# A change to a kernel

A Trainium2 kernel in Tile for eight cores. Each change is traced through the code before it is run; then its result is given, and at the end why.

## The inputs

From the reference program:

~~~python
kernel_name = 'mk_hybrid_d1_jaxref_r8_86414c'
~~~

The reference program's inputs, by name, type and shape, before any split over the cores:

~~~text
L0_attn_a_x: bfloat16 [4, 1024, 256]
L0_attn_a_q_w: bfloat16 [256, 256]
L0_attn_a_q_b: bfloat16 [256]
L0_attn_a_k_w: bfloat16 [256, 256]
L0_attn_a_k_b: bfloat16 [256]
L0_attn_a_v_w: bfloat16 [256, 256]
L0_attn_a_v_b: bfloat16 [256]
L0_attn_a_o_w: bfloat16 [256, 256]
L0_attn_a_o_b: bfloat16 [256]
L0_attn_b_Wq: bfloat16 [256, 256]
L0_attn_b_bq: bfloat16 [256]
L0_attn_b_Wk: bfloat16 [256, 256]
L0_attn_b_bk: bfloat16 [256]
L0_attn_b_Wv: bfloat16 [256, 256]
L0_attn_b_bv: bfloat16 [256]
L0_attn_b_Wo: bfloat16 [256, 256]
L0_attn_b_bo: bfloat16 [256]
L0_ffn_sw1: bfloat16 [2, 256, 176]
L0_ffn_sb1: bfloat16 [2, 176]
L0_ffn_sw2: bfloat16 [2, 176, 256]
L0_ffn_sb2: bfloat16 [2, 256]
L0_ffn_rw1: bfloat16 [32, 256, 176]
L0_ffn_rb1: bfloat16 [32, 176]
L0_ffn_rw2: bfloat16 [32, 176, 256]
L0_ffn_rb2: bfloat16 [32, 256]
L0_ffn_router_w: bfloat16 [256, 32]
L0_ffn_router_b: bfloat16 [32]
~~~

## The kernel

This version passes the check below.

~~~python
import numpy as np
import ml_dtypes
import concourse.bass as bass
import concourse.tile as tile
from concourse import mybir
BF = mybir.dt.bfloat16
F32 = mybir.dt.float32
AF = mybir.ActivationFunctionType
OP = mybir.AluOpType
AX = mybir.AxisListType
NT = 44
GROUPS = ((0,), (1,), (2,), (3,))
ORDER = tuple((L, g) for L in range(2) for g in range(len(GROUPS)))
NEG = -1.0e30
BIG = 3.0e38
def input_shard_spec():
    return {"L0_attn_a_x": (("core_a", "core_b"), None, None)}
class Slots:
    def __init__(self):
        self.t = 0
        self.work = {}
        self.ready = {}
        self.busy_m = False
        self.f_until = 0
        self.p_until = 0
        self.pool_until = 0
    def at(self, dt, ph, fn):
        self.work.setdefault(self.t + dt, {}).setdefault(ph, []).append(fn)
    def mark(self, key, dt):
        self.ready[key] = self.t + dt
    def ok(self, key):
        return self.ready.get(key, 1 << 30) <= self.t
    def drive(self, procs, until=1 << 30):
        idle = 0
        while (procs or self.work) and self.t < until:
            for p in list(procs):
                try:
                    next(p)
                except StopIteration:
                    procs.remove(p)
            cur = self.work.get(self.t, {})
            idle = 0 if cur else idle + 1
            assert idle < 100, "no progress"
            for ph in range(8):
                for fn in cur.get(ph, ()):
                    fn()
            self.work.pop(self.t, None)
            self.t += 1
def _consts():
    bf = ml_dtypes.bfloat16
    loc = np.arange(512)
    half, r = loc // 64, loc % 64
    kk = np.arange(128)
    maskb = np.where(kk[None, :] <= kk[:, None], 0.0, NEG).astype(np.float32)
    feac = np.zeros((2, 16, 4, 2, 128), np.float32)
    fear = np.zeros((2, 16, 512), np.float32)
    for c in range(2):
        own = 128 * half + 64 * c + r
        par = 128 * half + 64 * (1 - c) + r
        lim_own = half
        lim_par = half + (1 if c == 0 else 0)
        for s, (key, lim) in enumerate(((own, lim_own), (par, lim_par))):
            k4 = key.reshape(4, 128)
            feac[c, 0, :, s, :] = (k4 // 256) * 256
            feac[c, 1, :, s, :] = k4 % 256
            for i in range(1, 9):
                feac[c, 1 + i, :, s, :] = lim.reshape(4, 128) == i
        fear[c, 0] = -((own // 256) * 256)
        fear[c, 1] = -(own % 256)
        for i in range(1, 9):
            fear[c, 1 + i] = np.where(half < i, NEG, 0.0)
    fsel = np.zeros((16, 2, 2, 128), np.float32)
    for hh in range(4):
        for f in range(10):
            for L in range(2):
                if f >= 2:
                    fsel[f, L, :, 32 * hh + 19 + f] = 1.0
                elif L == 0:
                    fsel[f, L, 0, 32 * hh + 16 + f] = 1.0
                    fsel[f, L, 1, 32 * hh + 18 + f] = 1.0
    cst = np.zeros((128, 4), np.float32)
    for hh in range(4):
        cst[32 * hh + 18 : 32 * hh + 21, 0] = 1.0
        cst[32 * hh + 16 : 32 * hh + 18, 1] = 1.0
        cst[32 * hh + 20, 2] = 1.0
    ident = np.eye(128, dtype=np.float32)
    bsel = np.zeros((128, 2, 128), np.float32)
    for p in range(128):
        bsel[p, p // 64, 32 * ((p % 64) // 16) + p % 16] = 1.0
    sel = np.zeros((128, 128), np.float32)
    for p in range(128):
        sel[p // 4, p] = 1.0
    return dict(
        maskqk=maskb.astype(bf),
        maskkq=np.ascontiguousarray(maskb.T).astype(bf),
        feac=feac.reshape(2, 16, 1024).astype(bf),
        fear=fear.astype(bf),
        fsel=fsel.reshape(16, 512).astype(bf),
        cst=cst,
        ident=ident.astype(bf),
        sel=sel.astype(bf),
        bsel=bsel.reshape(128, 256).astype(bf),
    )
def kernel(tc, ins, outs):
    nc = tc.nc
    out = outs[0]
    K = _consts()
    dr = {k: nc.inline_tensor(v, name="cst_" + k) for k, v in K.items()}
    pid_sp = nc.sync.partition_id()
    c_sp = pid_sp % 2
    pid_v = nc.vector.partition_id()
    from contextlib import ExitStack
    with ExitStack() as st:
        W = st.enter_context(tc.sbuf_pool(name="w", bufs=1))
        P = st.enter_context(tc.sbuf_pool(name="p", bufs=1))
        WK = st.enter_context(tc.sbuf_pool(name="wk", bufs=2))
        HP = st.enter_context(tc.sbuf_pool(name="hp", bufs=8))
        PS = st.enter_context(tc.psum_pool(name="ps", bufs=2))
        PM = st.enter_context(tc.psum_pool(name="pm", bufs=2))
        PE2 = st.enter_context(tc.psum_pool(name="pe2", bufs=2))
        PY = st.enter_context(tc.psum_pool(name="py", bufs=1))
        PO = st.enter_context(tc.psum_pool(name="po", bufs=1))
        def ps(shape, dt=F32):
            return PS.tile(shape, dt, name="s", tag="s")
        xv = ins["L0_attn_a_x"][0].rearrange("(m h s r) d -> s h r m d", m=4, h=2, s=2, r=64)
        NG = range(len(GROUPS))
        n_of = [len(ms) for ms in GROUPS]
        xa = [P.tile([128, 4, 256], BF, name=f"xa{s}") for s in range(2)]
        xb = [[xa[s][:, GROUPS[g][0] : GROUPS[g][0] + n_of[g], :] for s in range(2)] for g in NG]
        def xload(m0, m1):
            for s in range(2):
                idx = c_sp if s == 0 else 1 - c_sp
                if m1 - m0 == 1:
                    nc.sync.dma_start(out=xa[s][:, m0, :], in_=xv[bass.ds(idx, 1), :, :, m0, :][0])
                    continue
                for h in range(2):
                    nc.sync.dma_start(
                        out=xa[s][64 * h : 64 * h + 64, m0:m1, :],
                        in_=xv[bass.ds(idx, 1), h, :, m0:m1, :][0],
                    )
        def const(name, shape, dt, dyn=False, eng=None):
            t = W.tile(shape, dt, name="k_" + name)
            src = dr[name][bass.ds(c_sp, 1), :, :][0] if dyn else dr[name][:, :]
            (eng or nc.sync).dma_start(out=t[:], in_=src)
            return t
        I = lambda n: ins["L0_" + n]
        def wload(name, eng, perm=False):
            t = W.tile([128, 2, 256], BF, name="raw_" + name)
            pat = "(p k) c -> p k c" if perm else "(k p) c -> p k c"
            eng.dma_start(out=t[:], in_=I(name)[:, :].rearrange(pat, p=128))
            return t
        def bcast_load(ap, n, name):
            t = W.tile([128, n], BF, name=name)
            nc.sync.dma_start(out=t[:], in_=ap.unsqueeze(0).broadcast_to([128, n]))
            return t
        pads = {}
        for n in ("WCa", "WRa", "WCb", "WRb"):
            pads[n] = W.tile([128, 2, 4, 4, 32], BF, name=n)
        feac = W.tile([128, 1024], BF, name="feac")
        fear = W.tile([128, 512], BF, name="fear")
        fsel = W.tile([128, 512], BF, name="fsel")
        for t in (fsel, feac, fear):
            nc.vector.memset(t[:], 0.0)
        raw = {}
        warm = W.tile([128, 4], F32, name="warm")
        xload(0, 1)
        ident = const("ident", [128, 128], BF, eng=nc.scalar)
        for n in ("attn_a_q_w", "attn_a_k_w", "attn_a_v_w"):
            raw[n] = wload(n, nc.scalar)
        cst = const("cst", [128, 4], F32)
        bsel = const("bsel", [128, 256], BF)
        bb = W.tile([128, 4, 2], BF, name="bb")
        for i, n in enumerate(("attn_a_q_b", "attn_a_k_b", "attn_b_bk", "attn_b_bq")):
            nc.sync.dma_start(out=bb[:, i, :], in_=I(n)[:].rearrange("(k p) -> p k", p=128))
        nc.sync.dma_start(out=fsel[0:16, :], in_=dr["fsel"][:, :])
        nc.sync.dma_start(out=feac[0:16, :], in_=dr["feac"][bass.ds(c_sp, 1), :, :][0])
        nc.sync.dma_start(out=fear[0:16, :], in_=dr["fear"][bass.ds(c_sp, 1), :, :][0])
        nhalf = W.tile([128, 4], F32, name="nhalf")
        nc.gpsimd.memset(nhalf[:], -0.5)
        for n in ("WCa", "WRa"):
            nc.gpsimd.memset(pads[n][:], 0.0)
        nc.vector.memset(warm[:], 0.0)
        nc.scalar.activation(warm[:], warm[:], AF.Exp)
        maskqk = const("maskqk", [128, 128], BF)
        xload(1, 4)
        biasp = W.tile([128, 4, 4], F32, name="biasp")
        def mkbias():
            bp = ps([128, 2, 4, 2])
            for gg in range(2):
                nc.tensor.matmul(
                    bp[:, gg], bsel[:, 128 * gg : 128 * gg + 128], bb[:].rearrange("p i k -> p (i k)"),
                    start=(gg == 0), stop=True, skip_group_check=True,
                )
            bo = biasp[:].rearrange("p i (k gg) -> p gg i k", gg=2)
            for i, (sc, col) in enumerate(((0.25, 0), (1.0, 1), (0.25, 2), (1.0, 3))):
                nc.vector.tensor_scalar(
                    out=bo[:, :, i], in0=bp[:, :, i], scalar1=sc, scalar2=cst[:, col : col + 1], op0=OP.mult, op1=OP.add
                )
        maskkq = const("maskkq", [128, 128], BF)
        raw["attn_a_o_w"] = wload("attn_a_o_w", nc.sync)
        rw = W.tile([128, 2, 32], BF, name="rw")
        nc.sync.dma_start(out=rw[:], in_=I("ffn_router_w")[:, :].rearrange("(p k) c -> p k c", p=128))
        sel = const("sel", [128, 128], BF)
        vbc = W.tile([128, 2, 2], BF, name="vbc")
        for i, n in enumerate(("attn_a_v_b", "attn_b_bv")):
            nc.sync.dma_start(out=vbc[:, i, :], in_=I(n)[:].rearrange("(k p) -> p k", p=128))
        obb = [bcast_load(I("attn_a_o_b")[:], 256, "oba"), bcast_load(I("attn_b_bo")[:], 256, "obb")]
        W1 = W.tile([128, 2, 32, 176], BF, name="W1")
        W1f = W1[:].rearrange("p k e h -> p k (e h)")
        def W1R(t):
            return 128, lambda k: W1f[:, k, t : t + 44 * 127 + 1 : 44]
        W1s = W.tile([128, 2, 2, 176], BF, name="W1s")
        W2 = W.tile([128, NT, 256], BF, name="W2")
        W2s = W.tile([128, 3, 256], BF, name="W2s")
        B2 = W.tile([34, 256], BF, name="B2")
        nc.sync.dma_start(out=W1s[:], in_=I("ffn_sw1")[:, :, :].rearrange("e (p k) h -> p e k h", p=128))
        nc.sync.dma_start(out=W2s[:, 0:2, :], in_=I("ffn_sw2")[:, 0:128, :].rearrange("e p d -> p e d"))
        for e in range(2):
            nc.sync.dma_start(out=W2s[48 * e : 48 * e + 48, 2, :], in_=I("ffn_sw2")[e, 128:176, :])
        w0s = W.tile([128, 2, 176], BF, name="w0s")
        w0r = W.tile([128, 32], BF, name="w0r")
        w0 = W.tile([128, 32, 176], BF, name="w0")
        nc.sync.dma_start(out=w0s[:], in_=I("ffn_sw1")[:, 0, :].unsqueeze(0).broadcast_to([128, 2, 176]))
        nc.sync.dma_start(out=w0r[:], in_=I("ffn_router_w")[0, :].unsqueeze(0).broadcast_to([128, 32]))
        nc.sync.dma_start(out=B2[0:32, :], in_=I("ffn_rb2")[:, :])
        nc.sync.dma_start(out=B2[32:34, :], in_=I("ffn_sb2")[:, :])
        W1r = W.tile([128, 32, 2, 176], BF, name="W1r")
        for q in range(4):
            nc.sync.dma_start(
                out=W1r[:, 8 * q : 8 * q + 8, :, :].rearrange("p e k h -> p e (k h)"),
                in_=I("ffn_rw1")[8 * q : 8 * q + 8, :, :].rearrange("e (p k) h -> p e (k h)", p=128),
            )
            nc.sync.dma_start(
                out=w0[:, 8 * q : 8 * q + 8, :],
                in_=I("ffn_rw1")[8 * q : 8 * q + 8, 0, :].unsqueeze(0).broadcast_to([128, 8, 176]),
            )
        w2v = I("ffn_rw2")[:, :, :].rearrange("e h d -> (e h) d").rearrange("(p t) d -> p t d", t=NT)
        def load2():
            for tq in range(4):
                nc.sync.dma_start(out=W2[:, 11 * tq : 11 * tq + 11, :], in_=w2v[:, 11 * tq : 11 * tq + 11, :])
            for n in ("attn_b_Wq", "attn_b_Wk", "attn_b_Wv"):
                raw[n] = wload(n, nc.sync, perm=True)
            raw["attn_b_Wo"] = wload("attn_b_Wo", nc.sync)
        def transpose_w(n, perm=True):
            tps = ps([128, 2, 256], BF)
            for k in range(2):
                for o in range(2):
                    src = raw[n][:, o, k::2] if perm else raw[n][:, o, 128 * k : 128 * k + 128]
                    nc.tensor.transpose(tps[:, k, 128 * o : 128 * o + 128], src, ident[:])
            return tps
        def padded(src, scale, name, eng):
            t = pads[name]
            if name[2] == "b":
                nc.gpsimd.memset(t[:], 0.0)
            if eng is nc.scalar:
                for k in range(2):
                    nc.scalar.activation(
                        t[:, k, :, :, 0:16].rearrange("p g h d -> p (g h) d"),
                        src[:, k, :].rearrange("p (c d) -> p c d", d=16), AF.Copy, scale=scale,
                    )
                return t
            for k in range(2):
                (eng or nc.vector).tensor_scalar(
                    out=t[:, k, :, :, 0:16].rearrange("p g h d -> p (g h) d"),
                    in0=src[:, k, :].rearrange("p (c d) -> p c d", d=16),
                    scalar1=scale, scalar2=None, op0=OP.mult,
                )
            return t
        def plain(src, name):
            t = W.tile([128, 2, 256], BF, name=name)
            nc.scalar.copy(t[:], src[:])
            return t
        WC, WR, WV, WO = [None, None], [None, None], [None, None], [None, None]
        eps = 1e-5
        S = Slots()
        def ln_a(tiles):
            n = len(tiles)
            mv = WK.tile([128, n, 2], F32, name=f"mv{n}", bufs=3)
            for i, t in enumerate(tiles):
                bs = WK.tile([128, 6], F32, name="bs")
                nc.vector.bn_stats(out=bs[:], in_=t)
                nc.vector.bn_aggr(out=mv[:, i, :], in_=bs[:])
            rs = WK.tile([128, n], F32, name=f"rs{n}", bufs=3)
            nc.gpsimd.tensor_scalar(out=rs[:], in0=mv[:, :, 1], scalar1=eps, scalar2=0.0, op0=OP.add, op1=OP.add)
            nc.gpsimd.tensor_tensor(out=rs[:], in0=rs[:], in1=nhalf[:, 0:n], op=OP.pow)
            return mv, rs
        def ln_b(tiles, mvrs, one=False):
            mv, rs = mvrs
            xns = []
            for i, t in enumerate(tiles):
                xn = WK.tile([128, 256], BF, name="xn", bufs=6)
                nc.vector.tensor_scalar(
                    out=xn[:], in0=t, scalar1=mv[:, i, 0:1], scalar2=rs[:, i : i + 1],
                    op0=OP.subtract, op1=OP.mult,
                )
                if one:
                    nc.vector.memset(xn[:, 0:1], 1.0)
                xns.append(xn)
            return xns
        def ln_stats(tiles, one=False):
            return ln_b(tiles, ln_a(tiles), one)
        def fill(cnt):
            if S.f_until >= S.t + 5:
                return
            t = ps([128, 512])
            for _ in range(cnt):
                nc.tensor.matmul(t[:], ident[:], feac[:, 0:512], start=True, stop=True, skip_group_check=True)
        def ln_turn(xns, dst, copy=None):
            for i, xn in enumerate(xns):
                tp = ps([128, 2, 128], BF)
                for k in range(2):
                    nc.tensor.transpose(tp[:, k, :], xn[:, k::2], ident[:])
                (copy or nc.vector.tensor_copy)(dst[:, :, 128 * i : 128 * i + 128], tp[:])
        def ln_slots(tiles, dst, d, one=False):
            box = []
            S.at(0, 5, lambda: box.extend(ln_stats(tiles, one)))
            S.at(d, 5, lambda: ln_turn(box, dst))
        RT = [P.tile([128, 4, 4, 128], BF, name=f"RT{L}") for L in range(2)]
        CT = [P.tile([128, 4, 4, 2, 128], BF, name=f"CT{L}") for L in range(2)]
        V = [P.tile([128, 4, 2, 16, 17], BF, name=f"V{L}") for L in range(2)]
        NM = [P.tile([128, 4, 32], BF, name=f"NM{i}") for i in range(4)]
        nmi = [0]
        def proj_qd(L, g, qd, xO, xP):
            m0, n = GROUPS[g][0], n_of[g]
            crp = ps([128, 384])
            cpf = crp[:, 0:256]
            cp = cpf.rearrange("p (m s k) -> p m s k", m=n, s=2)
            rp = crp[:, 256:384]
            for k in range(2):
                for s, xs in enumerate((xO, xP)):
                    nc.tensor.matmul(
                        cp[:, :, s, :], WC[L][:, k, qd, :, :].rearrange("p h d -> p (h d)"), xs[:, k, :],
                        start=(k == 0 and s == 0), stop=(k == 1), skip_group_check=True,
                    )
            nc.tensor.matmul(
                cpf, fsel[:, 256 * L : 256 * L + 128], feac[:, 256 * m0 : 256 * (m0 + n)],
                start=False, stop=True, skip_group_check=True,
            )
            for k in range(2):
                nc.tensor.matmul(
                    rp, WR[L][:, k, qd, :, :].rearrange("p h d -> p (h d)"), xO[:, k, :],
                    start=False, stop=False, skip_group_check=True,
                )
            nc.tensor.matmul(
                rp, fsel[:, 256 * L + 128 : 256 * L + 256], fear[:, 128 * m0 : 128 * (m0 + n)], start=False, stop=True,
                skip_group_check=True,
            )
            nc.scalar.activation(
                CT[L][:, qd, m0 : m0 + n].rearrange("p m s k -> p (m s k)"), cpf,
                AF.Identity, bias=biasp[:, 2 * L, qd : qd + 1],
            )
            nc.scalar.activation(
                RT[L][:, qd, m0 : m0 + n, :].rearrange("p m q -> p (m q)"), rp,
                AF.Identity, bias=biasp[:, 2 * L + 1, qd : qd + 1],
            )
        def proj_v(L, g, i, xO, xP):
            m = GROUPS[g][i]
            vp = ps([128, 2, 256])
            for s, xs in enumerate((xO, xP)):
                for k in range(2):
                    nc.tensor.matmul(
                        vp[:, s, :], xs[:, k, 128 * i : 128 * i + 128], WV[L][:, k, :],
                        start=(s == 0 and k == 0), stop=(k == 1), skip_group_check=True,
                    )
            nc.scalar.copy(
                V[L][:, m, :, :, 0:16].rearrange("p s h d -> p (s h) d"),
                vp[:].rearrange("p s (h d) -> p (s h) d", d=16),
            )
        def project(L, g, xO, xP):
            for qd in range(4):
                S.at(0, 5, lambda qd=qd: proj_qd(L, g, qd, xO, xP))
                S.mark(("proj", L, g, qd), 1)
                S.p_until = S.t + 2
                yield
                if qd == 0:
                    for i in range(n_of[g]):
                        S.at(0, 5, lambda i=i: proj_v(L, g, i, xO, xP))
                        S.mark(("v", L, g), 1)
                        yield
        RM = {}
        mcount, ecount = [0], [0]
        def mbank():
            mcount[0] += 1
            if S.t >= S.f_until and mcount[0] % 3 == 0:
                return PY.tile([128, 512], F32, name="y", tag="y")
            return PM.tile([128, 512], F32, name="m", tag="m")
        def ebank():
            ecount[0] += 1
            if S.t >= S.f_until and S.t >= S.p_until and ecount[0] % 3 == 0:
                return ps([128, 512])
            return PE2.tile([128, 512], F32, name="e", tag="e")
        def max_pair(L, g, qd, m, ch, pair, box):
            nch = 1 if m < 2 else 2
            ncols = min(256 * (m + 1) - 512 * ch, 512)
            hs = (2 * pair, 2 * pair + 1)
            tiles = {}
            def mms():
                for hh in hs:
                    tiles[hh] = mbank()
                    nc.tensor.matmul(
                        tiles[hh][:, 0:ncols],
                        RT[L][32 * hh : 32 * hh + 32, qd, m, :],
                        CT[L][32 * hh : 32 * hh + 32, qd, 2 * ch : 2 * ch + ncols // 256].rearrange("p m s k -> p (m s k)"),
                        start=True, stop=True, skip_group_check=True,
                    )
            def red():
                if "mx" not in box:
                    box["mx"] = WK.tile([128, 4, nch], F32, name=f"mx{nch}", bufs=4)
                for hh in hs:
                    if ch == nch - 1:
                        nc.tensor.matmul(
                            tiles[hh][:, ncols - 256 : ncols - 128], ident[:], maskqk[:],
                            start=False, stop=True, skip_group_check=True,
                        )
                for hh in hs:
                    nc.vector.tensor_reduce(
                        out=box["mx"][:, hh, ch : ch + 1], in_=tiles[hh][:, 0:ncols], axis=AX.X, op=OP.max
                    )
            S.at(0, 0, mms)
            S.at(0, 1, red)
        def max_done(L, g, qd, i, box):
            m = GROUPS[g][i]
            def neg():
                nm = NM[nmi[0] % 4]
                nmi[0] += 1
                box["nm"] = nm
                mx = box["mx"]
                if m < 2:
                    nc.vector.tensor_scalar(
                        out=nm[:, :, 20], in0=mx[:, :, 0], scalar1=-1.0, scalar2=None, op0=OP.mult
                    )
                else:
                    nc.vector.tensor_reduce(out=nm[:, :, 20], in_=mx[:], axis=AX.X, op=OP.max, negate=True)
            def turn():
                if i == 0:
                    RM[L, g, qd] = WK.tile([128, 256], BF, name="rm", bufs=4)
                tp = ps([128, 128], BF)
                nc.tensor.transpose(tp[:], box["nm"][:].rearrange("p h d -> p (h d)"), ident[:])
                nc.vector.tensor_tensor(
                    out=RM[L, g, qd][:, 128 * i : 128 * i + 128], in0=RT[L][:, qd, m, :], in1=tp[:], op=OP.add
                )
            S.at(0, 1, neg)
            S.at(1, 5, turn)
        def proc_max():
            for L, g in ORDER:
                for qd in range(4):
                    while not S.ok(("proj", L, g, qd)):
                        S.busy_m = False
                        yield
                    S.busy_m = True
                    for i, m in enumerate(GROUPS[g]):
                        box = {}
                        nch = 1 if m < 2 else 2
                        for ch in range(nch):
                            for j in range(2):
                                max_pair(L, g, qd, m, ch, S.t % 2, box)
                                if ch == nch - 1 and j == 1:
                                    max_done(L, g, qd, i, box)
                                    if i == n_of[g] - 1:
                                        S.mark(("rm", L, g, qd), 2)
                                yield
            S.busy_m = False
        def exp_units(g):
            ms = GROUPS[g]
            units, cur, used = [], [], 0
            for km in range(ms[-1] + 1):
                i0 = next(i for i, m in enumerate(ms) if m >= km)
                nq = 128 * (len(ms) - i0)
                if used + 2 * nq > 512:
                    units.append(cur)
                    cur, used = [], 0
                cur.append((km, i0, nq, used))
                used += 2 * nq
            units.append(cur)
            return units
        def exp_pair(L, g, qd, unit, pair, ob):
            ms = GROUPS[g]
            hs = (2 * pair, 2 * pair + 1)
            total = unit[-1][3] + 2 * unit[-1][2]
            tiles, pts = {}, {}
            def mms():
                for hh in hs:
                    tiles[hh] = ebank()
                st = True
                for km, i0, nq, c0 in unit:
                    for s in range(2):
                        for hh in hs:
                            nc.tensor.matmul(
                                tiles[hh][:, c0 + s * nq : c0 + (s + 1) * nq],
                                CT[L][32 * hh : 32 * hh + 32, qd, km, s, :],
                                RM[L, g, qd][32 * hh : 32 * hh + 32, 128 * i0 : 128 * i0 + nq],
                                start=st, stop=True, skip_group_check=True,
                            )
                        st = False
            def ex():
                for km, i0, nq, c0 in unit:
                    if km in ms:
                        for hh in hs:
                            nc.tensor.matmul(
                                tiles[hh][:, c0 : c0 + 128], ident[:], maskkq[:], start=False, stop=True,
                                skip_group_check=True,
                            )
                for hh in hs:
                    pts[hh] = WK.tile([128, 512], BF, name=f"P{hh}", tag=f"P{hh}", bufs=3)
                    nc.scalar.activation(pts[hh][:, 0:total], tiles[hh][:, 0:total], AF.Exp)
            def pv():
                if not ob:
                    ob.append(PO.tile([128, 512], F32, name="o", tag="o"))
                    ob.append(True)
                for hh in hs:
                    h = 4 * qd + hh
                    for km, i0, nq, c0 in unit:
                        for i in range(i0, len(ms)):
                            for s in range(2):
                                c = c0 + s * nq + 128 * (i - i0)
                                nc.tensor.matmul(
                                    ob[0][:, 68 * i + 17 * hh : 68 * i + 17 * hh + 17], pts[hh][:, c : c + 128], V[L][:, km, s, h, :],
                                    start=ob[1], stop=True, skip_group_check=True,
                                )
                                ob[1] = False
            S.at(0, 0, mms)
            S.at(0, 1, ex)
            S.at(1, 3, pv)
        def norm(qd, ob, on, n):
            oq = ob[0][:, 0 : 68 * n].rearrange("p (i h d) -> p i h d", i=n, h=4)
            rec = WK.tile([128, n, 4, 1], F32, name=f"rec{n}")
            nc.vector.reciprocal(rec[:], oq[:, :, :, 16:17])
            nc.vector.tensor_tensor(
                out=on[:, :, 4 * qd : 4 * qd + 4, :], in0=oq[:, :, :, 0:16],
                in1=rec[:].broadcast_to([128, n, 4, 16]), op=OP.mult,
            )
        def out_turn(on, oTs, n):
            for i in range(n):
                tp = ps([128, 2, 128], BF)
                for k in range(2):
                    nc.tensor.transpose(
                        tp[:, k, :], on[:, i, 8 * k : 8 * k + 8, :].rearrange("p h d -> p (h d)"), ident[:]
                    )
                oT = WK.tile([128, 2, 128], BF, name="oT", bufs=4)
                nc.scalar.copy(oT[:], tp[:])
                oTs.append(oT)
        def out_proj(L, g, oTs):
            for i in range(n_of[g]):
                yp = ps([128, 256])
                for k in range(2):
                    nc.tensor.matmul(yp[:], oTs[i][:, k, :], WO[L][:, k, :], start=(k == 0), stop=(k == 1))
                nc.vector.tensor_tensor(out=X[g][:, i, :], in0=X[g][:, i, :], in1=yp[:], op=OP.add)
        def proc_exp():
            for L, g in ORDER:
                n = n_of[g]
                on = WK.tile([128, n, 16, 16], BF, name=f"on{n}")
                units = exp_units(g)
                for qd in range(4):
                    while not (S.ok(("rm", L, g, qd)) and S.ok(("v", L, g))):
                        yield
                    ob = []
                    for u in units:
                        for j in range(2):
                            exp_pair(L, g, qd, u, 1 - S.t % 2, ob)
                            if u is units[-1] and j == 1:
                                S.at(1, 3, lambda qd=qd, ob=ob, on=on, n=n: norm(qd, ob, on, n))
                                if qd == 3:
                                    oTs = []
                                    S.at(2, 1, lambda on=on, oTs=oTs, n=n: out_turn(on, oTs, n))
                                    S.at(2, 5, lambda L=L, g=g, oTs=oTs: out_proj(L, g, oTs))
                                    S.mark(("x", L, g), 2)
                            yield
        G = [P.tile([128, n_of[g], 34], BF, name=f"G{g}") for g in NG]
        def router(g, xT):
            n = n_of[g]
            lp = ps([128, n, 32])
            for i in range(n):
                for k in range(2):
                    nc.tensor.matmul(
                        lp[:, i, :], xT[:, k, 128 * i : 128 * i + 128], rw[:, k, :],
                        start=(i == 0 and k == 0), stop=(k == 1), skip_group_check=True,
                    )
            lg = WK.tile([128, n, 32], F32, name=f"lg{n}")
            nc.vector.tensor_copy(lg[:], lp[:])
            m8 = WK.tile([128, n, 8], F32, name=f"m8{n}")
            nmx = WK.tile([128, n], F32, name=f"nmx{n}")
            ex = WK.tile([128, n, 32], F32, name=f"ex{n}")
            sm = WK.tile([128, n], F32, name=f"sm{n}")
            for i in range(n):
                nc.vector.max(out=m8[:, i, :], in_=lg[:, i, :])
            nc.vector.tensor_scalar(out=nmx[:], in0=m8[:, :, 0], scalar1=-1.0, scalar2=None, op0=OP.mult)
            for i in range(n):
                nc.scalar.activation(ex[:, i, :], lg[:, i, :], AF.Exp, bias=nmx[:, i : i + 1])
                nc.vector.scalar_tensor_tensor(
                    out=ex[:, i, :], in0=lg[:, i, :], scalar=m8[:, i, 5:6], in1=ex[:, i, :],
                    op0=OP.is_ge, op1=OP.mult, accum_out=sm[:, i : i + 1],
                )
            nc.vector.reciprocal(sm[:], sm[:])
            for i in range(n):
                nc.vector.tensor_scalar(
                    out=G[g][:, i, 0:32], in0=ex[:, i, :], scalar1=sm[:, i : i + 1], scalar2=None, op0=OP.mult
                )
        GT, GB = {}, {}
        def gates(L, g):
            n = n_of[g]
            gp = ps([34, 128 * n], BF)
            for i in range(n):
                nc.tensor.transpose(gp[:, 128 * i : 128 * i + 128], G[g][:, i, :], ident[:])
            GT[L, g] = WK.tile([34, 128 * n], BF, name=f"gT{n}")
            nc.vector.tensor_copy(GT[L, g][:], gp[:])
        def gates2(L, g):
            n = n_of[g]
            gbp = ps([128, 128 * n])
            nc.tensor.matmul(gbp[:], sel[0:34, :], GT[L, g][:], start=True, stop=True)
            GB[L, g] = WK.tile([128, 128 * n], BF, name=f"gb{n}")
            nc.vector.tensor_copy(GB[L, g][:], gbp[:])
        def w1s(t):
            if t < 2:
                return 128, lambda k: W1s[:, t, k, 0:128]
            return 96, lambda k: W1x[:, k, :]
        def w2s(t):
            return (W2s[:, t, :], 128) if t < 2 else (W2s[0:96, 2, :], 96)
        def ffn(L, g, xT, xres, dst):
            fb = {}
            n = n_of[g]
            nq = 128 * n
            per = 4 // n
            jobs = [(lo, min(lo + per, 3), True) for lo in range(0, 3, per)]
            jobs += [(lo, lo + per, False) for lo in range(0, NT, per)]
            def yacc(i, lhsT, rhs):
                if "y" not in fb:
                    fb["y"] = PY.tile([128, n, 256], F32, name="y", tag="y")
                    fb["st"] = True
                nc.tensor.matmul(fb["y"][:, i, :], lhsT, rhs, start=fb["st"], stop=True, skip_group_check=True)
                fb["st"] = False
            def first(lo, hi, shared, hsb):
                hp = ps([128, per, nq])
                hs = HP.tile([128, per, nq], BF, name="hs", tag="hs")
                hsb.append(hs)
                w1f = w1s if shared else W1R
                for i, t in enumerate(range(lo, hi)):
                    kk, aps = w1f(t)
                    for k in range(2):
                        nc.tensor.matmul(
                            hp[0:kk, i, :], aps(k), xT[:, k, :],
                            start=(i == 0 and k == 0), stop=(k == 1), skip_group_check=True,
                        )
                if not shared:
                    nc.scalar.activation(hs[:], hp[:], AF.Relu)
                else:
                    full = min(hi, 2) - lo
                    if full > 0:
                        nc.scalar.activation(hs[:, 0:full, :], hp[:, 0:full, :], AF.Relu, scale=0.5)
                    if hi == 3:
                        nc.scalar.activation(hs[0:96, 2 - lo, :], hp[0:96, 2 - lo, :], AF.Relu, scale=0.5)
            def gate(hsb, eng):
                eng.tensor_tensor(
                    out=hsb[0][:], in0=hsb[0][:],
                    in1=GB[L, g][:].unsqueeze(1).broadcast_to([128, per, nq]), op=OP.mult,
                )
            def second(lo, hi, shared, hsb):
                for i, t in enumerate(range(lo, hi)):
                    w2, kk = w2s(t) if shared else (W2[:, t, :], 128)
                    for q in range(n):
                        yacc(q, hsb[0][0:kk, i, 128 * q : 128 * q + 128], w2)
            def bias2():
                for q in range(n):
                    yacc(q, GT[L, g][:, 128 * q : 128 * q + 128], B2[:, :])
            gslot = S.ready["gb", L, g]
            for j, (lo, hi, shared) in enumerate(jobs):
                hsb = []
                S.f_until = S.t + 5
                a = (lo, hi, shared, hsb)
                S.at(0, 2, lambda a=a: first(*a))
                if not shared:
                    eng = nc.vector if S.t < S.pool_until or (not S.busy_m and j % 3) else nc.gpsimd
                    S.at(max(0, gslot - S.t), 2, lambda hsb=hsb, eng=eng: gate(hsb, eng))
                    S.at(max(3, gslot + 2 - S.t), 4, lambda a=a: second(*a))
                else:
                    S.at(2, 4, lambda a=a: second(*a))
                if j == 4:
                    S.at(max(1, gslot - S.t), 4, bias2)
                if j == len(jobs) - 1:
                    def fin():
                        for q in range(n):
                            nc.vector.tensor_tensor(
                                out=dst[:, q, :], in0=xres[:, q, :], in1=fb["y"][:, q, :], op=OP.add
                            )
                    S.at(3, 4, fin)
                yield
        base = [None, None]
        def mkbase(L):
            if L == 0:
                WO[0] = plain(transpose_w("attn_a_o_w", perm=False), "WOa")
            else:
                WV[1], WO[1] = raw["attn_b_Wv"], raw["attn_b_Wo"]
            bp = ps([128, 256])
            for k in range(2):
                nc.tensor.matmul(
                    bp[:], vbc[:, L, k : k + 1].broadcast_to([128, 128]), WO[L][:, k, :], start=(k == 0), stop=(k == 1)
                )
            b_ = W.tile([128, 256], F32, name=f"base{L}")
            nc.vector.tensor_tensor(out=b_[:], in0=bp[:], in1=obb[L][:], op=OP.add)
            base[L] = b_
        X = [P.tile([128, n_of[g], 256], F32, name=f"X{g}") for g in NG]
        xO = [P.tile([128, 2, 128 * n_of[g]], BF, name=f"xO{g}") for g in NG]
        xP = [P.tile([128, 2, 128 * n_of[g]], BF, name=f"xP{g}") for g in NG]
        xF = [P.tile([128, 2, 128 * n_of[g]], BF, name=f"xF{g}") for g in NG]
        W1x = W.tile([128, 2, 96], BF, name="W1x")
        def late():
            for k in range(2):
                nc.gpsimd.tensor_tensor(out=rw[:, k, :], in0=rw[:, k, :], in1=w0r[:], op=OP.subtract)
                nc.gpsimd.tensor_tensor(out=W1s[:, :, k, :], in0=W1s[:, :, k, :], in1=w0s[:], op=OP.subtract)
            for e in range(2):
                nc.gpsimd.tensor_copy(W1x[:, :, 48 * e : 48 * e + 48], W1s[:, e, :, 128:176])
                nc.sync.dma_start(out=W1x[0:1, 0, 48 * e : 48 * e + 48], in_=I("ffn_sb1")[e, 128:176].unsqueeze(0))
            nc.sync.dma_start(out=rw[0:1, 0, :], in_=I("ffn_router_b")[:].unsqueeze(0))
            nc.sync.dma_start(out=W1s[0:1, :, 0, :], in_=I("ffn_sb1")[:, :].unsqueeze(0))
        def fold(q, k, eng):
            eng.tensor_tensor(
                out=W1[:, k, 4 * q : 4 * q + 4, :], in0=W1r[:, 4 * q : 4 * q + 4, k, :],
                in1=w0[:, 4 * q : 4 * q + 4, :], op=OP.subtract,
            )
            if k == 0:
                nc.sync.dma_start(
                    out=W1[0:1, 0, 4 * q : 4 * q + 4, :], in_=I("ffn_rb1")[4 * q : 4 * q + 4, :].unsqueeze(0)
                )
        def addbase(L, g):
            for mm in range(n_of[g]):
                nc.gpsimd.tensor_tensor(
                    out=X[g][:, mm, :], in0=(xb[g][0] if L == 0 else X[g])[:, mm, :], in1=base[L][:], op=OP.add
                )
        def exchange(g):
            with tc.collective(replica_groups=[list(range(8))], shared_outs=[ev[g][:]], sems=1) as cc:
                (recv,) = cc.sems
                cc.remote_dma_broadcast_einops(
                    ev[g][:], xO[g][:].rearrange("p k c -> p (k c)"), remote_sem=recv, repeat="R p f -> S p R f"
                )
                cc.wait_inc(recv, 16, acquire=[ev[g][:]])
            evq = ev[g][:].rearrange("p (b s) f -> p b s f", s=2)
            nc.vector.tensor_copy(
                xP[g][:].rearrange("p k c -> p (k c)"),
                evq[:, bass.ds(pid_v // 2, 1), bass.ds(1 - pid_v % 2, 1), :].rearrange("p a b f -> p (a b f)"),
            )
        ov = out[:, :, :].rearrange("b (m h c r) d -> b c h r m d", m=4, h=2, c=2, r=64)
        def output(g, yo):
            with tc.collective(replica_groups=[list(range(8))], shared_outs=[ev[g][:]], sems=1) as cc:
                (recv,) = cc.sems
                cc.remote_dma_broadcast_einops(
                    ev[g][:], yo[:].rearrange("p m c -> p (m c)"), remote_sem=recv, repeat="R p f -> S p R f"
                )
                cc.wait_inc(recv, 16, acquire=[ev[g][:]])
            for h in range(2):
                for c in range(2):
                    for i, m in enumerate(GROUPS[g]):
                        (nc.sync if c == 0 else nc.scalar).dma_start(
                            out=ov[:, c, h, :, m, :].rearrange("b r d -> r b d"),
                            in_=ev[g][64 * h : 64 * h + 64, c::2, 256 * i : 256 * i + 256],
                        )
        ev = [P.tile([128, 8, 256 * n_of[g]], BF, name=f"ev{g}") for g in NG]
        yo = [P.tile([128, n_of[g], 256], BF, name=f"yo{g}") for g in NG]
        def setup0():
            WC[0] = padded(transpose_w("attn_a_q_w"), 0.25, "WCa", None)
            WR[0] = padded(transpose_w("attn_a_k_w"), 1.0, "WRa", nc.scalar)
        def setup1():
            WV[0] = plain(transpose_w("attn_a_v_w"), "WVa")
        def padb():
            WC[1] = padded(raw["attn_b_Wk"], 0.25, "WCb", nc.gpsimd)
            WR[1] = padded(raw["attn_b_Wq"], 1.0, "WRb", nc.gpsimd)
        def xtiles(g):
            return [X[g][:, i, :] for i in range(n_of[g])]
        LNB = {}
        def proc_proj():
            def src(g, s):
                return [xb[g][s][:, i, :] for i in range(n_of[g])]
            def pre(g, stage):
                for s in range(2):
                    if stage == 0:
                        LNB[g, s] = ln_a(src(g, s))
                    elif stage == 1:
                        LNB[g, s] = ln_b(src(g, s), LNB[g, s])
                    else:
                        ln_turn(LNB[g, s], (xO, xP)[s][g], nc.scalar.copy if g == 0 and s else None)
            def begin():
                pre(0, 0)
                nc.gpsimd.memset(V[0][:, :, :, :, 16:17], 1.0)
                for t in NM:
                    nc.gpsimd.memset(t[:], 0.0)
                for t in G:
                    nc.gpsimd.memset(t[:, :, 32:34], 0.5)
                nc.gpsimd.memset(V[1][:, :, :, :, 16:17], 1.0)
                pre(0, 1)
                setup0()
                pre(0, 2)
                mkbias()
                setup1()
            S.at(0, 5, begin)
            for g in NG[1:]:
                for stage in range(3):
                    S.at((0, 2, 4, 6)[g] + stage, 5, lambda g=g, stage=stage: pre(g, stage))
            yield
            S.at(6, 5, lambda: mkbase(0))
            S.at(7, 6, lambda: [addbase(0, i) for i in NG])
            S.at(8, 6, late)
            pq = [(q, 0) for q in range(8)] + [(q, 1) for q in range(2)]
            for i, (q, k) in enumerate(pq):
                S.at(4 + i, 7, lambda q=q, k=k: fold(q, k, nc.gpsimd))
            for q in range(2, 8):
                S.at(8 + q, 7, lambda q=q: fold(q, 1, nc.vector))
            S.at(9, 7, load2)
            S.at(17, 7, padb)
            for g in NG:
                yield from project(0, g, xO[g], xP[g])
            S.at(0, 5, lambda: mkbase(1))
            yield
            for g in NG:
                while not S.ok(("xo", g)):
                    yield
                yield from project(1, g, xO[g], xP[g])
        def proc_ln():
            for L, g in ORDER:
                while not S.ok(("x", L, g)):
                    yield
                box = []
                S.at(0, 6, lambda g=g, box=box: box.append(ln_a(xtiles(g))))
                S.at(1, 1, lambda g=g, box=box: box.append(ln_b(xtiles(g), box[0], True)))
                S.at(1, 5, lambda L=L, g=g, box=box: (fill(6 if L + g else 2), ln_turn(box[1], xF[g])))
                S.at(2, 0, lambda: fill(2))
                S.at(2, 1, lambda g=g: router(g, xF[g]))
                S.at(3, 5, lambda L=L, g=g: gates(L, g))
                S.at(4, 1, lambda L=L, g=g: gates2(L, g))
                S.mark(("xf", L, g), 2)
                S.mark(("gb", L, g), 4)
        def proc_ffn():
            for L, g in ORDER:
                while not S.ok(("xf", L, g)):
                    yield
                yield from ffn(L, g, xF[g], X[g], X[g] if L == 0 else yo[g])
                if L == 0:
                    box = []
                    S.at(3, 5, lambda g=g, box=box: box.append(ln_a(xtiles(g))))
                    S.at(4, 1, lambda g=g, box=box: box.append(ln_b(xtiles(g), box[0])))
                    S.at(4, 5, lambda g=g, box=box: ln_turn(box[1], xO[g]))
                    S.at(4, 6, lambda g=g: exchange(g))
                    S.at(6, 6, lambda g=g: addbase(1, g))
                    S.mark(("xo", g), 9)
                    S.pool_until = S.t + 8
                else:
                    S.at(2, 6, lambda g=g: output(g, yo[g]))
        procs = [proc_max(), proc_exp(), proc_ln(), proc_ffn(), proc_proj()]
        with tc.manual_schedule(engines={mybir.EngineType.PE, mybir.EngineType.DVE, mybir.EngineType.Pool}):
            S.drive(procs, until=18)
        with tc.manual_schedule(engines={mybir.EngineType.PE}):
            S.drive(procs)
~~~

## The check

Each version is built for the chip and then run in the instruction-level simulator with its race detector on. The run must end, and the outputs must be finite and agree with the reference within bounds. A version can fail by a data race, a semaphore race, a deadlock, NaN or inf, wrong values, a read of memory that it has not written, or a refusal by the build. The simulator fills memory that was never written with NaN and refuses most reads of bytes that still belong to an earlier tile. Tile gives a tile its slot at its first write; tiles of one tag take their slots in the order in which the code first writes them, while other ready work may be reordered; a deadlock over slots is found when the kernel is built.

## Change 1, to the kernel above

~~~diff
--- before.py
+++ after.py
@@ -41,7 +41,7 @@
             cur = self.work.get(self.t, {})
             idle = 0 if cur else idle + 1
             assert idle < 100, "no progress"
-            for ph in range(8):
+            for ph in (0, 1, 2, 3, 4, 4.5, 5, 6, 7):
                 for fn in cur.get(ph, ()):
                     fn()
             self.work.pop(self.t, None)
@@ -299,8 +299,8 @@
             return xns
         def ln_stats(tiles, one=False):
             return ln_b(tiles, ln_a(tiles), one)
-        def fill(cnt):
-            if S.f_until >= S.t + 5:
+        def fill(cnt, force=False):
+            if S.f_until >= S.t + 5 and not force:
                 return
             t = ps([128, 512])
             for _ in range(cnt):
@@ -473,7 +473,7 @@
                 used += 2 * nq
             units.append(cur)
             return units
-        def exp_pair(L, g, qd, unit, pair, ob):
+        def exp_pair(L, g, qd, unit, pair, ob, last):
             ms = GROUPS[g]
             hs = (2 * pair, 2 * pair + 1)
             total = unit[-1][3] + 2 * unit[-1][2]
@@ -520,7 +520,7 @@
                                 ob[1] = False
             S.at(0, 0, mms)
             S.at(0, 1, ex)
-            S.at(1, 3, pv)
+            S.at(*((0, 4.5) if last else (1, 3)), pv)
         def norm(qd, ob, on, n):
             oq = ob[0][:, 0 : 68 * n].rearrange("p (i h d) -> p i h d", i=n, h=4)
             rec = WK.tile([128, n, 4, 1], F32, name=f"rec{n}")
@@ -556,14 +556,16 @@
                     ob = []
                     for u in units:
                         for j in range(2):
-                            exp_pair(L, g, qd, u, 1 - S.t % 2, ob)
-                            if u is units[-1] and j == 1:
-                                S.at(1, 3, lambda qd=qd, ob=ob, on=on, n=n: norm(qd, ob, on, n))
-                                if qd == 3:
-                                    oTs = []
-                                    S.at(2, 1, lambda on=on, oTs=oTs, n=n: out_turn(on, oTs, n))
-                                    S.at(2, 5, lambda L=L, g=g, oTs=oTs: out_proj(L, g, oTs))
-                                    S.mark(("x", L, g), 2)
+                            end = u is units[-1] and j == 1
+                            last = end and qd == 3
+                            exp_pair(L, g, qd, u, 1 - S.t % 2, ob, last)
+                            if end:
+                                S.at(*((0, 4.5) if last else (1, 3)), lambda qd=qd, ob=ob, on=on, n=n: norm(qd, ob, on, n))
+                            if last:
+                                oTs = []
+                                S.at(1, 1, lambda on=on, oTs=oTs, n=n: out_turn(on, oTs, n))
+                                S.at(1, 5, lambda L=L, g=g, oTs=oTs: out_proj(L, g, oTs))
+                                S.mark(("x", L, g), 1)
                             yield
         G = [P.tile([128, n_of[g], 34], BF, name=f"G{g}") for g in NG]
         def router(g, xT):
@@ -673,6 +675,8 @@
                     S.at(max(3, gslot + 2 - S.t), 4, lambda a=a: second(*a))
                 else:
                     S.at(2, 4, lambda a=a: second(*a))
+                if L + g == 0 and j < 4:
+                    S.at(0, 3, lambda: fill(1, True))
                 if j == 4:
                     S.at(max(1, gslot - S.t), 4, bias2)
                 if j == len(jobs) - 1:
~~~

### Trace

1. The hunks in order.
 - `drive` walks phases `(0, 1, 2, 3, 4, 4.5, 5, 6, 7)`. It touches only the order of emission.
 - `fill` gains `force`. It touches PSUM tag "s" (2 buffers), `ident` and `feac`.
 - `exp_pair` gains `last`. For the last pair `pv` goes to `(0, 4.5)` in place of `(1, 3)`. It touches tag "o", the `P{hh}` tiles and `V`.
 - `proc_exp`: for the last pair of a group, `norm` moves to `(0, 4.5)`, `out_turn` to `(1, 1)`, `out_proj` to `(1, 5)`, and the mark of `("x", L, g)` goes from +2 to +1. It touches `on`, `oT`, `X[g]` and everything keyed on "x".
 - `ffn`: for `L + g == 0` and j < 4, one forced `fill(1)` at `(0, 3)`.

2. Is any work put at a phase that the loop skips? The phases used are 0 to 7 and 4.5, and the tuple holds all of them. `cur` is fetched before the phase loop, but callbacks call no `S.at`; generators do, and they run earlier in the slot. Nothing is dropped.

3. Does `pv` of the last pair run after its own exponentials? `ex` is at `(0, 1)` and `pv` at `(0, 4.5)` of the same slot, so `pts[hh]` exists. The pair before it (j=0, slot t-1) has `pv` at slot t phase 3, still ahead of slot t phase 4.5. So `ob[0]` is made and `ob[1]` becomes False there at the latest, and the `start=True` matmul remains first in that bank. The Trainium skill's PSUM page says that a first_mm clears the bits of the bank over the quadrants written; only one is issued per `ob`, so the sums survive. `norm` is appended after `exp_pair`'s `pv` in the same phase list, hence later. Closed.

4. Tag "o" has one buffer. Quad 2's `norm` is at slot t-1 phase 3 when quad 3 fills t-1 and t (m = 0), appended after that slot's quad 2 `pv`. Quad 3's tile is first written at slot t phase 3. The next group's earliest `pv` is slot t+2 phase 3, after the moved `norm`. The single slot is freed in time.

5. `out_turn` at slot t+1 phase 1 reads `on`, whose quads 0–2 were normalised earlier and quad 3 at slot t phase 4.5. `out_proj` at slot t+1 phase 5 follows, and `ln_a` is placed by `proc_ln` at slot t+1 phase 6, after the `X[g]` addition. Locally the chain holds.

6. The forced fill: `ps([128, 512])` takes one 2 KiB bank and is written by one matmul from `ident` and `feac`, both loaded or cleared long before. It is never read. At phase 3 the preceding `first` tile already has its Relu issued, so no "s" tile is waiting on a later PE instruction. No fault is seen here.

7. The chain for group 0 now starts a slot earlier. What must be ready by then? The absolute slots follow by hand.
 - `proc_proj` yields in slot 0, then in slot 1 registers the delayed work and quad 0 of `project(0, 0)`, marking proj 0 for slot 2. Slot 2 is `proj_v`; quads 1, 2, 3 are slots 3, 4, 5, ready at 4, 5, 6.
 - `proc_max`, m = 0, nch = 1: quad 0 at slots 2, 3 with "rm" ready at 5; quad 1 at 4, 5 (ready 7); quad 2 at 6, 7 (ready 9); quad 3 at 8, 9 (ready 11).
 - `proc_exp`: quad 0 at 5, 6; quad 1 at 7, 8; quad 2 at 9, 10; quad 3 at 11, 12. The last pair is in slot 12.

8. With t = 12, `out_proj` is at slot 13 (formerly 14). It needs `WO[0]` and `addbase(0, 0)`. `S.at(6, 5, ... mkbase(0))` from slot 1 is slot 7; `S.at(7, 6, ...)` for `addbase` is slot 8. Both are earlier.

9. "x" is ready at 13, so `proc_ln` fires in slot 13: `ln_a` 13/6, `ln_b` 14/1, `ln_turn` 14/5, `router` 15/1, "xf" ready at 15, "gb" at 17. `late` ran at slot 9, so `rw`, `W1s` and `W1x` are folded and loaded before the router and the shared job.

10. `ffn(0, 0)` now begins in slot 15. With per = 4 the jobs are j=0 `(0, 3, True)`, then j=1 `(0, 4, False)`. So j=0's `first` is at 15/2 and j=1's `first` is at 16/2. Before the change "x" was ready at 14, "xf" at 16, and j=1's `first` was at 17/2.

11. What does j=1 read? `W1R(t)` gives `W1f[:, k, t : t + 44 * 127 + 1 : 44]`. Column 44p + t lies in expert (44p + t)//176 = p//4, so p = 0..127 spans all 32 experts, for k = 0 and k = 1. All of `W1` must be written before slot 16 phase 2.

12. Who writes `W1`? Only `fold`, plus DMAs of row 0 for k = 0.
 - Pool folds: `S.at(4 + i, 7, ...)` from slot 1, i = 0..9, slots 5 to 14. They cover (q, 0) for q = 0..7 and (0, 1), (1, 1).
 - Vector folds: `for q in range(2, 8): S.at(8 + q, 7, ... fold(q, 1, nc.vector))` from slot 1: q = 2 at slot 11, q = 5 at 14, q = 6 at 15, q = 7 at 16, all at phase 7.
 So `fold(7, 1)`, which writes `W1[:, 1, 28:32, :]`, is emitted at 16/7, while j=1's `first` reads those bytes at 16/2. Formerly 16/7 came before 17/2, with no slot to spare.

13. Could dependency tracking or reordering rescue this? Dependences come from the order of tracing: the matmul is traced before the fold, so the fold becomes a write after the read and is made to wait for it. Slot 16 is also inside `until=18`, where PE, DVE and Pool follow the written order. No race arises; the order is simply the wrong one. `W1` sits in pool "w" with its own tile and no other writer of k = 1, experts 28–31. The stationary operand for hidden rows p = 112..127 therefore holds never-written bytes in the k = 1 matmuls of t = 0..3.

14. The consequence: the simulator's fill there is NaN, which enters `hp` at partitions 112–127 and then `hs`, the `y` sum and X[0]. Job j=2 at 17/2 sees the completed fold; only j=1 is spoilt, but that suffices on every run.

15. The remaining place is `load2` at slot 10, which precedes `second` of j=1 at slot 19, so `W2` is in order. `GB` is emitted at 17/1 and j=1's gate at 17/2, also in order.

16. Weighing: the reordered attention tail and the fills hold. The certain fault, on every schedule, is that the earlier "x" mark pulls the first routed job to slot 16 phase 2, ahead of `fold(7, 1, nc.vector)` at slot 16 phase 7. The forecast is a failure by reading part of `W1` that was never written; NaN in the results would be its downstream sign.

Verdict before the run: it reads memory that it has not written, or goes out of bounds (chance of passing: 4 in 100).

### Result

The version read memory that it had not written, or went out of bounds.

~~~text
concourse.bass_interp.WorkerFailure: Worker process crashed during simulation: 1 (exit code 1), 2 (exit code 1), 3 (exit code 1), 4 (exit code 1), 5 (exit code 1), 6 (exit code 1), 7 (exit code 1), 8 (exit code 1)
Worker 1 raised RuntimeError: Attempt to read data for sbuf tensor W1_188 (id: 33) accessed memory that's partially uninitialized
(The other workers' errors are in this exception's `raised`, and on stderr.)
~~~

## Trying a fix

Steps 11 to 13 found it: the uninitialized part of `W1_188`, reported by worker 1, is what `fold(7, 1, nc.vector)` writes at 16/7, after the read at 16/2. The six Vector folds need to start one slot earlier; delaying "xf" would undo the earlier start.

~~~diff
--- before.py
+++ after.py
@@ -806,5 +806,5 @@
                 S.at(4 + i, 7, lambda q=q, k=k: fold(q, k, nc.gpsimd))
             for q in range(2, 8):
-                S.at(8 + q, 7, lambda q=q: fold(q, 1, nc.vector))
+                S.at(7 + q, 7, lambda q=q: fold(q, 1, nc.vector))
             S.at(9, 7, load2)
             S.at(17, 7, padb)
~~~

The Vector folds now fall in slots 10 to 15, and the last Pool fold stays in slot 14, so all of `W1` is written before 16/2. The folds take no new tile and read only `W1r` and `w0`, whose loads are traced at the start, so no slot count changes. A fault in the shortened tail or the forced fills could still have been hidden, but the slots counted by hand leave tags "s", "o" and "y" free in time. Chance of passing: 90 in 100.

The patched version passed the check.

The run confirms that moving the six Vector folds one slot earlier cures the fault in the check; the patched version was not run on a chip. It gives up no part of the change; only q = 7 had to move. Its last Vector fold, at 15/7, still leaves no whole slot before 16/2. The forecast says that "the slots counted by hand" leave "y" free, but no printed step counts tag "y".

## Why change 1 failed

The rule comes from the code: `drive` emits slot by slot and phase by phase, and Tile takes its dependences from that order, so a read emitted before its only writer takes unwritten bytes. In the original kernel job j=1 came at 17/2, after the same fold at 16/7; that one slot protected it.

A chip would be harmed too (not run): by the code's order the matmul would use whatever SBUF held as weights.

The trace in hindsight. The verdict was right. Step 12 decided it, with the read found in step 10. The slots recount as written: last pair 12, "x" 13, "xf" 15, "gb" 17, Vector folds 11 to 16, Pool folds 5 to 14. Step 14 goes wrong in the simulator's behaviour: "the simulator's fill there is NaN, which enters `hp`"; the message shows the read itself refused, so no NaN was carried on in this run. Step 16 already put the read first. The failing message does not itself test steps 3 to 6 on the moved tail and the fills; the patched version, which keeps them, passed the same check.

To carry over. When a change to a slot-driven schedule brings a ready mark forward, recompute the slot and phase of every first read that hangs on it against the last write of the bytes it reads, where those are prepared at fixed slots, as with `fold` into `W1` here.
